# A change to a kernel

A Trainium2 kernel in Tile. Each change is traced through the code before it is run; then its result is given, and at the end why.

## The inputs

From the reference program:

~~~python
kernel_name = 'mk_gnn_resnorm_d4_gnn_r32_29bca6'
~~~

The reference program's inputs, by name, type and shape:

~~~text
x: float32 [3125, 128]
src: int32 [100000]
dst: int32 [100000]
edge_attr_32: float32 [100000, 32]
edge_attr_64: float32 [100000, 64]
edge_weight: float32 [100000]
L0_gnn_msg_w1: float32 [320, 128]
L0_gnn_msg_b1: float32 [128]
L0_gnn_ln1_g: float32 [128]
L0_gnn_ln1_b: float32 [128]
L0_gnn_msg_w2: float32 [128, 128]
L0_gnn_msg_b2: float32 [128]
L0_gnn_upd_w1: float32 [256, 128]
L0_gnn_upd_b1: float32 [128]
L0_gnn_ln2_g: float32 [128]
L0_gnn_ln2_b: float32 [128]
L0_gnn_upd_w2: float32 [128, 128]
L0_gnn_upd_b2: float32 [128]
L1_gnn_beta: float32 [1]
L1_gnn_eps: float32 [1]
L2_gnn_W1: float32 [160, 256]
L2_gnn_b1: float32 [256]
L2_gnn_g1: float32 [256]
L2_gnn_be1: float32 [256]
L2_gnn_W2: float32 [256, 128]
L2_gnn_b2: float32 [128]
L2_gnn_Wu: float32 [256, 128]
L2_gnn_bu: float32 [128]
L2_gnn_gu: float32 [128]
L2_gnn_beu: float32 [128]
L3_gnn_W: float32 [128, 256]
L3_gnn_b: float32 [128]
~~~

## The kernel

This version passes the check below. Parts that the changes do not touch are left out, as marked.

~~~python
from contextlib import ExitStack
from itertools import chain, count
import numpy as np
import concourse.bass as bass
import concourse.tile as tile
from concourse import mybir
from concourse.bass import ds
from concourse._compat import with_exitstack
F32 = mybir.dt.float32
BF = mybir.dt.bfloat16
I32 = mybir.dt.int32
I16 = mybir.dt.int16
F16 = mybir.dt.float16
AF = mybir.ActivationFunctionType
OP = mybir.AluOpType
AX = mybir.AxisListType
N = 3125
E = 100000
D = 128
NW = 25
NP = NW * 128
NPX = NP + 128
NT = 782
LAST = E - 128 * (NT - 1)
NG = 98
HT = 4
# ... lines 27 to 35 stand in the diff
BIG = float(2.0 ** 100)
def bc(ap, n=128):
    return bass.AP(tensor=ap.tensor, offset=ap.offset, ap=[[0, n]] + [list(a) for a in ap.ap[1:]])
def mid(ap, n):
    return ap[:, None, :].to_broadcast([ap.shape[0], n, ap.shape[1]])
def last(ap, n):
    return ap[:, :, None].to_broadcast([ap.shape[0], ap.shape[1], n])
def pn(t):
    return LAST if t == NT - 1 else 128
def half_tiles(h):
    return range(h * HT, min(NT, h * HT + HT))
def pair_tiles(q):
    return range(2 * q, min(NT, 2 * q + 2))
class Plan:
    LAG = {"pe": 150, "dve": 127, "act": 200, "pool": 200, "sp": 2200}
    def __init__(self):
# ... lines 52 to 77 left out
def gnn_kernel(ctx, tc, a, out):
    nc = tc.nc
    ctx.enter_context(tc.manual_schedule())
    V, S, T, G, SP = nc.vector, nc.scalar, nc.tensor, nc.gpsimd, nc.sync
    def pool(name, bufs=1, space=None, stack=ctx):
        kw = {} if space is None else {"space": space}
        return stack.enter_context(tc.tile_pool(name=name, bufs=bufs, **kw))
    P = pool("persist")
    DR = pool("dram", space=bass.MemoryType.DRAM)
# ... lines 87 to 90 left out
    ea3 = DR.tile([4, 32, NT * 128], BF, name="ea3")
    ohd = DR.tile([128, NH * HT, WIN], F32, name="ohd")
    penrow = DR.tile([NG, 1024], BF, name="penrow")
    erow = DR.tile([NG, 1024], F32, name="erow")
    ohld = DR.tile([128, NA * HT, 128], F32, name="ohld")
    lrow = DR.tile([NG, 1024], BF, name="lrow")
    accd = [DR.tile([NPX, D + 1], F32, name=f"accd{k}") for k in range(NACC)]
    def flat(d, c0, n, p=128):
        return bass.AP(tensor=d.tensor, offset=d.offset + c0, ap=[[0, p], [1, n]])
# ... lines 100 to 103 left out
    iota_col = P.tile([128, 1], F32, name="iota_col")
    G.iota(iota_col, pattern=[[1, 1]], base=0, channel_multiplier=1, allow_small_or_imprecise_dtypes=True)
    ident = P.tile([128, 128], F32, name="ident")
    V.tensor_scalar(ident, ji, 0.0, None, op0=OP.is_equal)
# ... lines 108 to 122 left out
    def window_bases():
        held = {}
        def base(h):
            g = h // 8
            if g not in held:
                held.clear()
                n = min(8, NH - g * 8)
# ... lines 130 to 135 left out
        live = [chain(*it) if isinstance(it, list) else it for it in its]
# ... lines 137 to 142 left out
        yield V.tensor_scalar(v, var, eps, None, op0=OP.add)
        yield V.tensor_scalar(r.bitcast(I32), v.bitcast(I32), -0.5, 1597463007.0, op0=OP.mult, op1=OP.add)
        yield V.tensor_tensor(t, r, r, op=OP.mult)
        yield V.scalar_tensor_tensor(t, t, -0.1875, v, op0=OP.mult, op1=OP.mult)
        yield V.scalar_tensor_tensor(r, t, 0.5625, r, op0=OP.add, op1=OP.mult)
        yield V.tensor_tensor(t, r, r, op=OP.mult)
        yield V.scalar_tensor_tensor(t, t, 64.0 / 9.0, v, op0=OP.mult, op1=OP.mult)
        yield V.scalar_tensor_tensor(t, t, -10.0 / 3.0, t, op0=OP.add, op1=OP.mult)
        yield V.scalar_tensor_tensor(r, t, 5.0, r, op0=OP.add, op1=OP.mult)
    def rstd(pl, var, k, newton, p=128, eps=EPS):
# ... lines 153 to 191 left out
    xT = P.tile([128, NP], F32, name="xT")
# ... lines 193 to 201 left out
    baserow = P.tile([1, NH], I32, name="baserow")
    basep = P.tile([128, NH], F32, name="basep")
# ... lines 204 to 209 left out
    ones3 = P.tile([3, 128], BF, name="ones3")
# ... lines 211 to 216 left out
    def prologue():
        with ExitStack() as st:
            W = pool("setup", stack=st)
            wk = pool("setup2", bufs=3, stack=st)
            PT = pool("pt", bufs=2, space=bass.MemoryType.PSUM, stack=st)
            PW = pool("pw", bufs=3, space=bass.MemoryType.PSUM, stack=st)
            PM = pool("pm", bufs=2, space=bass.MemoryType.PSUM, stack=st)
# ... lines 224 to 243 left out
            based = W.tile([128, NH], I32, name="based")
# ... lines 245 to 283 left out
            for g, i0, k in groups:
# ... lines 285 to 290 left out
                def take(h=h, k=k, sl=sl):
                    S.activation(xT[:, sl], h["pt"][:, :k].rearrange("p i d -> p (i d)"), AF.Copy)
                a0 = pl.add("pe", k * 400, turn, l_x[(i0 + 4) // 8], R.get(("pt", g - 2)))
                a1 = R["pt", g] = pl.add("act", 520, take, a0)
                ends = []
                for j0 in range(0, k, 2):
                    jn = min(2, k - j0)
                    def product(h=h, i0=i0, j0=j0, jn=jn):
# ... lines 299 to 301 left out
                        for j in range(jn):
                            w = slice((i0 + j0 + j) * 128, (i0 + j0 + j + 1) * 128)
                            T.matmul(t[:, j].rearrange("p a d -> p (a d)"), xT[:, w], Wab.rearrange("p a d -> p (a d)"),
# ... lines 305 to 307 left out
                    def second(h=h, j0=j0, jn=jn):
                        S.activation(h["tw"][:, j0:j0 + jn, 1], h["pp", j0][:, :jn, 1], AF.Copy)
                    b0 = pl.add("pe", jn * 640, product, a1, o_w, R.get(("pp", npp - 3)), ends[-1] if ends else None,
                                R.get(("end", g - 2)))
                    b1_ = pl.add("act", 290, second, b0)
# ... lines 313 to 320 left out
            junk = W.tile([NG, 1024], BF, name="junk")
# ... lines 322 to 324 left out
            def spans():
                V.tensor_tensor(bad[:, 1:3], dst_r[:, 511:1024:512], dst_r[:, 0:1024:512], op=OP.subtract)
                V.tensor_scalar(room, iota_col[:NG], NA / 2.0, float(WIN - WA), op0=OP.is_ge, op1=OP.mult)
                V.tensor_scalar(room, room, WA - 1.0, None, op0=OP.add)
# ... lines 329 to 341 left out
            basef = W.tile([128, NH], F32, name="basef")
            def relative():
                full = (NH - 1) * HT
                V.tensor_tensor(rel[:, :full].rearrange("p (g t) -> p g t", t=HT),
                                dst_f[:, :full].rearrange("p (g t) -> p g t", t=HT),
                                last(basef[:, :NH - 1], HT), op=OP.subtract)
                V.tensor_scalar(rel[:, full:], dst_f[:, full:], basef[:, NH - 1:NH], None, op0=OP.subtract)
            o = dve(200, lambda: V.tensor_copy(basef, based), l_bd)
            dve(200, lambda: V.tensor_scalar(basep, basef, iota_col, None, op0=OP.add), o)
# ... lines 351 to 353 left out
            o1 = dve(60, lambda: V.tensor_scalar(spare, iota_col, float(NP), None, op0=OP.add))
# ... lines 355 to 385 left out
            def weights_e2():
                for wr in wrs:
                    S.activation(wr[64:128], mid(w1e[64:128], 2), AF.Copy)
# ... lines 389 to 400 left out
            def powers():
                for t, sg in ((pw, -1.0), (pwi, 1.0)):
                    pe = wk.tile([128, 1], F32, name="pe")
                    V.tensor_scalar(pe, iota_col, sg * 8388608.0, (127.0 - sg * 63.0) * 8388608.0, op0=OP.mult, op1=OP.add)
                    V.tensor_copy(t.bitcast(I32), pe)
            def constants():
                V.tensor_scalar(iota_p1, iota_row[:, :NW], 1.0, None, op0=OP.add)
                V.tensor_scalar(ident16, ji, 0.0, None, op0=OP.is_equal)
# ... lines 409 to 465 left out
    def edges0():
        window_base = window_bases()
        with ExitStack() as st2:
            LD = pool("ld0", bufs=5, stack=st2)
            GP = pool("g0", bufs=5, stack=st2)
            OH = pool("oh0", bufs=2, stack=st2)
            YB = pool("y0", bufs=1, stack=st2)
            SM = pool("s0", bufs=3, stack=st2)
# ... lines 474 to 485 left out
            LDS, GS, O1, HS, YS, RS, PSF, PCS = {}, {}, {}, {}, {}, {}, {}, {}
            OL, GM, VI, DD, VS, RR, IX = {}, {}, {}, {}, {}, {}, {}
# ... lines 488 to 505 left out
            def gather(q):
                gt = GP.tile([128, 2, 2 * D], F32, name="gt")
# ... lines 508 to 511 left out
            def one_hots(h):
                dsts, srcs, er, oe, _ = LDS[h]
                ts = half_tiles(h)
                k, t0 = len(ts), ts[0]
                eq = OH.tile([128, HT, 128], F32, name="eq", bufs=5)
                oh = OH.tile([128, HT, WIN], F32, name="oh", bufs=5)
# ... lines 518 to 522 left out
            def hot_lane(h):
                ts = half_tiles(h)
                k = len(ts)
                sq = OH.tile([128, HT, 128], F32, name="sq")
                for j, t in enumerate(ts):
                    S.activation(sq[:, j, :], iota_row, AF.Square, bias=nl_f[:, t:t + 1])
                ohl = OH.tile([128, HT, 128], F32, name="ohl")
                S.activation(ohl[:, :k], sq[:, :k], AF.Relu, bias=ones_col, scale=-1.0)
                OL[h] = ohl
                if h < NA:
                    SP.dma_start(ohld[:, ts[0]:ts[-1] + 1], ohl[:, :k])
            def maxima(h):
                ts = half_tiles(h)
                k, t0 = len(ts), ts[0]
                er, eq = LDS.pop(h)[2], O1[h][1]
                gm = SM.tile([128, HT], F32, name="gm", bufs=6)
                df = SM.tile([128, HT], F32, name="df")
                GM[h] = (gm, df)
# ... lines 541 to 543 left out
                yield V.tensor_tensor(df[:, :k], e_c[:, t0:t0 + k], gm[:, :k], op=OP.subtract)
# ... lines 545 to 548 left out
            def hidden(q):
                h, o = divmod(q, 2)
                oe, wr = LDS[h][3:5]
                gt = GS.pop(q)
                ph = PH.tile([128, 2, 2 * D], F32, name="ph")
                for j in range(len(pair_tiles(q))):
                    c = o * 256 + j * 128
                    T.matmul(ph[:, j, :], ident, gt[:, j, :], start=True, stop=False)
                    for k in range(2):
                        T.matmul(ph[:, j, k * D:(k + 1) * D], oe[:, c:c + 128], wr[:, 1 - k], start=False, stop=(k == 1))
                HS[q] = ph
            def squares(q):
                ph = HS[q]
# ... lines 562 to 564 left out
                for j in range(len(pair_tiles(q))):
                    for k in range(2):
                        S.activation(jscr, ph[:, j, k * D:(k + 1) * D], AF.Square, scale=D ** -0.5,
                                     accum_out=VS[h][:, 2 * o + j, k:k + 1])
            def newton(h):
                k = len(half_tiles(h)) * 2
                var = VS.pop(h).rearrange("p a b -> p (a b)")[:, :k]
# ... lines 572 to 574 left out
            def clipped(q):
                h, o = divmod(q, 2)
                ph, r = HS.pop(q), RR[h]
# ... lines 578 to 584 left out
            def sums(q):
                h, o = divmod(q, 2)
                oh, eq = O1[h]
                y = YS.pop(q)
                if o == 0:
                    PSF[h] = PF.tile([128, 2 * WIN], F32, name="psf")
                psf = PSF[h]
                t0, t1 = half_tiles(h)[0], half_tiles(h)[-1]
                pc = PC.tile([128, 2, D + 3], F32, name="pc")
                for j, t in enumerate(pair_tiles(q)):
                    p = pn(t)
                    jj = 2 * o + j
                    T.matmul(psf[:, 0:WIN], y[:p, j, 0:D], oh[:p, jj, :], start=(t == t0), stop=(t == t1))
# ... lines 598 to 601 left out
                if pair_tiles(q)[-1] == t1:
                    for t in half_tiles(h):
                        p = pn(t)
                        T.matmul(psf[0:1, WIN:2 * WIN], ones_col[:p], oh[:p, t - t0, :], start=(t == t0), stop=(t == t1))
                PCS[q] = pc
            def rows_out(q):
                pc = PCS.pop(q)
# ... lines 609 to 612 left out
                ts = pair_tiles(q)
                if pn(ts[-1]) == 128:
                    S.activation(rows[:, 2 * o:2 * o + 2], pc, AF.Copy)
                else:
                    V.memset(rows, 0.0)
                    for j, t in enumerate(ts):
                        S.activation(rows[:pn(t), 2 * o + j, :], pc[:pn(t), j, :], AF.Copy)
            def entries(h):
                ts = half_tiles(h)
                k, t0 = len(ts), ts[0]
                rows, gm = RS[h], GM.pop(h)[0]
# ... lines 624 to 628 left out
                oi = OH.tile([128, HT, NW], F32, name="oi")
                vi = OH.tile([128, HT, 2, NW], F32, name="vi")
# ... lines 631 to 635 left out
                yield V.tensor_tensor(oi[:, :k], mid(iota_p1, k), last(i1[:, :k], NW), op=OP.is_equal)
# ... lines 637 to 646 left out
            def spread(h):
                ohl, vi = OL.pop(h), VI.pop(h)
                pm = pms[h % 2]
                for j, t in enumerate(half_tiles(h)):
# ... lines 651 to 653 left out
            def raise_max(h):
                k = len(half_tiles(h))
                pm = pms[h % 2]
                mx = SM.tile([128, NW], F32, name="mx")
                dd = OH.tile([128, HT + 1, NW], F32, name="dd")
# ... lines 659 to 664 left out
            def exp_max(h):
                k = len(half_tiles(h))
                S.activation(DD[h][:, :k + 1], DD[h][:, :k + 1], AF.Exp)
            def add_sums(h):
                k = len(half_tiles(h))
                pm, dd = pms[h % 2], DD.pop(h)
# ... lines 671 to 673 left out
            def add_window(h):
                psf = PSF.pop(h)
                b = window_base(h)
                yield V.tensor_tensor(accT[:, 0, ds(b, WIN)], accT[:, 0, ds(b, WIN)], psf[:, 0:WIN], op=OP.add)
                yield V.tensor_tensor(cntrow[:, ds(b, WIN)], cntrow[:, ds(b, WIN)], psf[0:1, WIN:2 * WIN], op=OP.add)
            def at(f, i, n):
                return f(i) if 0 <= i < n else iter(())
            for q in range(-8, NQ + 13):
                h, o = divmod(q, 2)
                if o == 0:
                    at(load, h + 4, NH)
# ... lines 685 to 690 left out
                if o == 0:
                    at(exp_max, h - 5, NH)
                at(rows_out, q - 5, NQ)
                at(squares, q, NQ)
                if o == 0:
                    at(hot_lane, h - 3, NH)
                    weave(at(newton, h - 1, NH),
                          [at(add_window, h - 3, NH), at(clipped, q - 3, NQ), at(one_hots, h + 1, NH)],
                          [at(add_sums, h - 5, NH)])
                else:
                    weave([at(entries, h - 3, NH), at(raise_max, h - 4, NH)],
                          [at(clipped, q - 3, NQ), at(maxima, h, NH)])
                at(sums, q - 4, NQ)
                if o == 0:
                    at(spread, h - 4, NH)
    def softmax_sums():
        GT = 8
        with ExitStack() as st2:
            LD = pool("ld0s", bufs=5, stack=st2)
            OH = pool("oh0s", bufs=3, stack=st2)
            PL = pool("pl0s", bufs=3, space=bass.MemoryType.PSUM, stack=st2)
            PT = pool("pt0s", bufs=2, space=bass.MemoryType.PSUM, stack=st2)
            PS = pool("ps0s", bufs=1, space=bass.MemoryType.PSUM, stack=st2)
            m3 = LD.tile([128, 3, NW], BF, name="m3", bufs=1)
# ... lines 715 to 721 left out
            pss = PS.tile([128, 2 * NW], F32, name="pss")
            ident_bf = LD.tile([128, 128], BF, name="ident_bf", bufs=1)
            V.tensor_copy(ident_bf, ident)
            L, A, B, C = {}, {}, {}, {}
            def span(g):
                return range(g * GT, min(NT, g * GT + GT))
            def load(g):
                n = len(span(g)) * 128
                lT = LD.tile([128, 1024], I32, name="lT")
                SP.dma_start(lT[:, :n], flat(a["src_r"], g * 1024, n))
                L[g] = lT
            def hot(g):
                n = len(span(g)) * 128
                olT = OH.tile([128, 1024], BF, name="olT")
                lT = L.pop(g)
                V.tensor_scalar(lT[:, :n], lT[:, :n], 127, None, op0=OP.bitwise_and)
                V.tensor_scalar(olT[:, :n], lT[:, :n], iota_col, None, op0=OP.is_equal)
                L[g] = olT
            def look(g):
                k = len(span(g))
                olT = L.pop(g)
                pl = PL.tile([128, GT, NW], F32, name="pl")
# ... lines 744 to 746 left out
                pt = PT.tile([128, GT, 128], BF, name="pt")
                for j in range(k):
                    T.transpose(pt[:, j, :], olT[:, j * 128:(j + 1) * 128], ident_bf)
                A[g] = (pl, pt)
            def turn(g):
                k = len(span(g))
                pl, pt = A[g]
                ohl = OH.tile([128, GT, 128], F16, name="ohl", bufs=4)
                S.activation(ohl[:, :k], pt[:, :k], AF.Copy)
                A[g] = pl
                B[g] = ohl
            def logits(g):
                k, t0 = len(span(g)), g * GT
                ohi = OH.tile([128, GT, NW], F32, name="ohi")
                V.tensor_tensor(ohi[:, :k], mid(iota_p1, k), last(ip1[:, t0:t0 + k], NW), op=OP.is_equal)
                mm = OH.tile([128, GT, NW], F32, name="mm")
                V.tensor_tensor(mm[:, :k], A.pop(g)[:, :k], ohi[:, :k], op=OP.mult)
                me = OH.tile([128, GT], F32, name="me")
# ... lines 765 to 768 left out
            def spread(g):
                k, t0 = len(span(g)), g * GT
                ohi = C.pop(g)
                hl = OH.tile([128, 2, GT], F16, name="hl")
                V.tensor_copy(hl[:, 0, :k], p_c[:, t0:t0 + k])
                V.tensor_tensor(hl[:, 1, :k], p_c[:, t0:t0 + k], hl[:, 0, :k], op=OP.subtract)
                vp = OH.tile([128, GT, 2, NW], F16, name="vp")
# ... lines 776 to 778 left out
            def sums(g):
                ohl, vp = B.pop(g), C.pop(g)
# ... lines 781 to 784 left out
            def at(f, i):
                if 0 <= i < NG:
                    f(i)
            for g in range(-4, NG + 3):
                at(load, g + 4)
                at(hot, g + 1)
                at(look, g)
                at(turn, g)
                at(sums, g - 2)
# ... lines 794 to 799 left out
    def nodes0(nh, m3, key, iota_k, niota):
        with ExitStack() as st2:
            NB = pool("nb0", stack=st2)
            wk = pool("nw0", bufs=4, stack=st2)
            PT = pool("nt0", bufs=1, space=bass.MemoryType.PSUM, stack=st2)
            PK = pool("nk0", bufs=1, space=bass.MemoryType.PSUM, stack=st2)
            PU = pool("nu0", bufs=3, space=bass.MemoryType.PSUM, stack=st2)
            PZ = pool("nz0", bufs=1, space=bass.MemoryType.PSUM, stack=st2)
            PO = pool("no0", bufs=2, space=bass.MemoryType.PSUM, stack=st2)
            rsum = NB.tile([128, NW], F32, name="rsum")
            li = NB.tile([NA // 2, 1024], I32, name="li")
            lb = NB.tile([NA // 2, 1024], BF, name="lb")
            mr = NB.tile([128, NW], F32, name="mr")
            kf = NB.tile([128, NW * WA], F32, name="kf")
            SP.dma_start(li, a["src_r"][0:NA // 2])
            G.iota(kf, pattern=[[1, NW * WA]], base=WA, channel_multiplier=0, allow_small_or_imprecise_dtypes=True)
# ... lines 816 to 822 left out
            pl.add("sp", 100, lambda: SP.dma_start(lrow[0:NA // 2], lb), o)
            pl.add("dve", 460, lambda: V.scalar_tensor_tensor(key, ip1[:, :NA * HT], float(WA), rel[:, :NA * HT],
# ... lines 825 to 832 left out
            for g, i0, k in groups:
# ... lines 834 to 857 left out
                def first(h=h, i0=i0, k=k):
                    h["pu"] = t = PU.tile([128, GW, D], F32, name="pu")
                    for j in range(k):
                        w = slice((i0 + j) * 128, (i0 + j + 1) * 128)
                        T.matmul(t[:, j], xT[:, w], U1[:, 0, :], start=True, stop=False)
                        T.matmul(t[:, j], accT[:, 0, w], WU, start=False, stop=False)
                        T.matmul(t[:, j], tot2[:, w], rows0, start=False, stop=True)
                def squares(h=h, k=k):
                    h["var"] = v = wk.tile([128, GW], F32, name="var")
                    sq = wk.tile([128, D], F32, name="sq")
                    for j in range(k):
                        S.activation(sq, h["pu"][:, j], AF.Square, scale=D ** -0.5, accum_out=v[:, j:j + 1])
                def normal(h=h, k=k):
                    h["z"] = z = wk.tile([128, GW, D], F32, name="z")
                    for j in range(k):
                        S.activation(z[:, j], h["pu"][:, j], AF.Copy, scale=h["r"][:, j:j + 1])
# ... lines 874 to 877 left out
                def relu(h=h, k=k):
                    h["rT"] = t = wk.tile([128, GW, D], F32, name="rT")
                    S.activation(t[:, :k], h["pz"][:, :k], AF.Relu, scale=g2c, bias=b2c)
                def second(h=h, i0=i0, k=k):
# ... lines 882 to 887 left out
                def roots(h=h, k=k):
                    h["sd"] = t = wk.tile([128, 2, GW], F32, name="sd")
                    S.activation(t[:, 0, :k], h["mv"][:, :k, 1], AF.Sqrt, bias=eps_c)
                    S.activation(t[:, 1, :k], h["mv"][:, :k, 1], AF.Sqrt, scale=float(D))
# ... lines 892 to 903 left out
                def rows(h=h, i0=i0, k=k):
# ... lines 905 to 908 left out
                    S.activation(t[:, :, D], mtab[:, i0:i0 + k], AF.Copy)
# ... lines 910 to 924 left out
                b0 = pl.add("pe", k * 430, second, a9, R.get(("po", g - 2)))
# ... lines 926 to 928 left out
                b3 = pl.add("dve", 75, lambda it=it, f=scales: (it.update(i=f()), next(it["i"])), b2)
                for _ in range(4):
                    b3 = pl.add("dve", 75, lambda it=it: next(it["i"]), b3)
                b4 = pl.add("dve", k * 300, rows, b3)
                b5 = R["po", g] = pl.add("dve", k * 260, layer_norm, b4)
                R["end", g] = pl.add("sp", 100, store, b4, b5)
            pl.run()
            G.memset(accT[:, 0], 0.0)
    def edges1(steps, nh, m3, key, iota_k, niota):
        base_a, base_g = window_bases(), window_bases()
        with ExitStack() as st2:
            GP = pool("g1", bufs=6, stack=st2)
            OH = pool("oh1", bufs=4, stack=st2)
            LA = pool("la1", bufs=4, stack=st2)
            OA = pool("oa1", bufs=3, stack=st2)
# ... lines 944 to 955 stand in the diff
            CW = NT * 32
            def part(c):
                return c * 512, min(512, CW - c * 512)
            def split_load(c):
                c0, n = part(c)
                XS[c] = SPL.tile([128, 512], F32, name="xe")
                SP.dma_start(XS[c][:, :n], ea_in[:, c0:c0 + n])
            def split(c):
                c0, n = part(c)
                x = XS.pop(c)
                o = SPL.tile([128, 4, 512], BF, name="xo")
                S.activation(o[:, 0, :n], x[:, :n], AF.Copy)
                S.activation(o[:, 3, :n], o[:, 0, :n], AF.Copy)
                V.tensor_tensor(x[:, :n], x[:, :n], o[:, 0, :n], op=OP.subtract)
                S.activation(o[:, 1, :n], x[:, :n], AF.Copy)
                V.tensor_tensor(o[:, 2, :n], x[:, :n], o[:, 1, :n], op=OP.subtract)
                SP.dma_start(ea_out[:, :, c0:c0 + n], o[:, :, :n])
            def gather(h):
                gt = GP.tile([128, HT, D + 1], F32, name="gt")
                for j, t in enumerate(half_tiles(h)):
                    G.indirect_dma_start(out=gt[:, j, :], out_offset=None, in_=tab1,
                                         in_offset=bass.IndirectOffsetOnAxis(ap=src_i[:, t:t + 1], axis=0))
                A[h] = gt
            def one_hots(h):
                ts = half_tiles(h)
                k, t0 = len(ts), ts[0]
                oh = OH.tile([128, HT, WIN], F32, name="oh")
                V.tensor_tensor(oh[:, :k], mid(iota_row[:, :WIN], k), last(rel[:, t0:t0 + k], WIN), op=OP.is_equal)
                SP.dma_start(ohd[:, t0:t0 + k], oh[:, :k])
                return oh
            def weights(h):
                ts = half_tiles(h)
                k, t0 = len(ts), ts[0]
                df = OH.tile([128, HT], F32, name="df")
# ... lines 990 to 1001 stand in the diff
                    T.matmul(psf, gt[:p, j, 0:D], ow[:p, j, :], start=(t == ts[0]), stop=(t == ts[-1]))
                PSF[h] = psf
            def add_window(h):
# ... lines 1005 to 1018 stand in the diff
                pl = PL.tile([128, HT, NW], F32, name="pl")
                for j in range(HT):
                    for q in range(3):
                        T.matmul(pl[:, j], ot[:, j * 128:(j + 1) * 128], m3[:, q], start=(q == 0), stop=(q == 2))
                PS[h] = pl
            def probs(h):
                t0 = h * HT
                pl = PS.pop(h)
                hi = OA.tile([128, HT, NW], F32, name="hi")
                V.tensor_tensor(hi, mid(iota_p1, HT), last(ip1[:, t0:t0 + HT], NW), op=OP.is_equal)
                V.tensor_tensor(hi, hi, pl, op=OP.mult)
                p = OA.tile([128, HT], F32, name="p")
                V.tensor_reduce(p, hi, axis=AX.X, op=OP.add)
                V.tensor_tensor(p, e_c[:, t0:t0 + HT], p, op=OP.subtract)
                S.activation(p, p, AF.Exp)
                p16 = OA.tile([128, HT], F16, name="p16")
                S.activation(p16, p, AF.Copy, scale=16384.0)
                p1 = OA.tile([128, HT], F32, name="p1")
                S.activation(p1, p16, AF.Copy)
                PS[h] = (p, p1)
            def rests(h):
                p, p1 = PS[h]
                p2 = OA.tile([128, HT], F32, name="p2")
                V.scalar_tensor_tensor(p2, p, 16384.0, p1, op0=OP.mult, op1=OP.subtract)
# ... lines 1043 to 1049 stand in the diff
                    kk = KA.tile([128, NW * WA], F16, name="kk", bufs=6)
                    V.tensor_scalar(kk, iota_k, key[:, t:t + 1], None, op0=OP.is_equal)
                    w1 = KA.tile([128, 128], F16, name="w1", bufs=8)
                    V.tensor_scalar(w1, niota, nl_f[:, t:t + 1], p1[:, j:j + 1], op0=OP.is_equal, op1=OP.mult)
                    w2 = KA.tile([128, 128], F16, name="w2", bufs=8)
                    S.activation(w2, ol[:, j], AF.Copy, scale=p2[:, j:j + 1])
                    KS[h].append((kk, w1, w2))
                one_hots(h)
            def pairs(h):
                pa = PA.tile([128, 2, 512], F32, name="pa")
                for j, (kk, w1, w2) in enumerate(KS.pop(h)):
                    for q, w in enumerate((w1, w2)):
                        for c, (i0, i1) in enumerate(chunks):
                            T.matmul(pa[:, c, 0:(i1 - i0) * WA], w, kk[:, i0 * WA:i1 * WA],
                                     start=(j == 0 and q == 0), stop=(j == HT - 1 and q == 1))
                AS[h] = pa
# ... lines 1066 to 1080 stand in the diff
            def add_a(g):
                ps = QS.pop(g)
                for o in range(GA):
                    b = base_a(g * GA + o)
                    V.tensor_tensor(accT[:, 0, ds(b, WA)], accT[:, 0, ds(b, WA)], ps[:, o * WA:(o + 1) * WA], op=OP.add)
# ... lines 1086 to 1108 stand in the diff
                if s_ % 2 == 0 and 0 <= c * 512 < CW:
                    split_load(c)
                if s_ % 2 == 1 and c >= 1 and (c - 1) * 512 < CW:
                    split(c - 1)
            assert not XS
    def nodes1(w1, b1x):
        with ExitStack() as st2:
            wk = pool("nw1", bufs=4, stack=st2)
            PT = pool("nt1", bufs=2, space=bass.MemoryType.PSUM, stack=st2)
            PX = pool("nx1", bufs=2, space=bass.MemoryType.PSUM, stack=st2)
            PP = pool("np1", bufs=3, space=bass.MemoryType.PSUM, stack=st2)
            pl, R, H, npp = Plan(), {}, {}, 0
            for g, i0, k in groups:
                sl = slice(i0 * 128, (i0 + k) * 128)
                h = H[g] = {}
                def turn(h=h, i0=i0, k=k):
# ... lines 1125 to 1140 left out
                def take_x(h=h, k=k, sl=sl):
                    S.activation(xT[:, sl], h["px"][:, :k].rearrange("p i d -> p (i d)"), AF.Copy)
# ... lines 1143 to 1150 left out
                for j0 in range(0, k, 2):
                    jn = min(2, k - j0)
                    def product(h=h, i0=i0, j0=j0, jn=jn):
# ... lines 1154 to 1156 left out
                        for j in range(jn):
                            w = slice((i0 + j0 + j) * 128, (i0 + j0 + j + 1) * 128)
                            T.matmul(t[:, j], xT[:, w], w1, start=True, stop=False)
                            T.matmul(t[:, j], ones3, b1x, start=False, stop=True)
                    def high(h=h, j0=j0, jn=jn):
                        S.activation(h["tw"][:, j0:j0 + jn, 0], h["pp", j0][:, :jn], AF.Copy)
# ... lines 1163 to 1175 left out
    def three_rows(pl, wk, name, row, n):
        r, m = (wk.tile([3, n], F32, name=q) for q in ("tr_r", "tr_m"))
        q = wk.tile([3, n], BF, name="tr_q")
# ... lines 1179 to 1186 left out
        x = pl.tile([3, n], BF, name=name)
        V.tensor_copy(x, m)
        return x
    def weights2(stk, stk1, done):
        WP = pool("w2", stack=stk)
        wk = pool("wk2", stack=stk1)
        pw = pool("pw2", space=bass.MemoryType.PSUM, stack=stk1)
# ... lines 1194 to 1214 left out
        g1 = load_row(WP, "l2_g1", 2 * D)
# ... lines 1216 to 1228 left out
        V.tensor_reduce(m1, pb, axis=AX.X, op=OP.max)
# ... lines 1230 to 1238 left out
        V.tensor_scalar(epss, sc, sc, EPS, op0=OP.mult, op1=OP.mult)
        yield
        Rb = WP.tile([128, 2, 2 * D], BF, name="Rb")
        wb = wk.tile([128, 2 * D], BF, name="wb")
# ... lines 1243 to 1246 left out
        V.tensor_tensor(wr, W1b, wb, op=OP.subtract)
# ... lines 1248 to 1250 left out
        V.tensor_tensor(wr, wr, wb, op=OP.subtract)
# ... lines 1252 to 1298 left out
        V.scalar_tensor_tensor(rell, rel, 1.0, rell, op0=OP.add, op1=OP.mult)
# ... lines 1300 to 1302 left out
        for c in range(0, 1024, n):
# ... lines 1304 to 1308 left out
            pen, penb = wk.tile([NG, n], F32, name="pen"), wk.tile([NG, n], BF, name="penb")
# ... lines 1310 to 1314 left out
    def edges2(g1, be1, W1b, Rb, epss):
        window_base = window_bases()
        with ExitStack() as st2:
            GP = pool("g2", bufs=5, stack=st2)
            OH = pool("oh2", bufs=8, stack=st2)
            SM = pool("s2", bufs=4, stack=st2)
            PH = pool("ph2", bufs=3, space=bass.MemoryType.PSUM, stack=st2)
            PF = pool("pf2", bufs=2, space=bass.MemoryType.PSUM, stack=st2)
            jscr = SM.tile([128, 2 * D], F32, name="jscr", bufs=1)
            LDS, GS, OS, HS, XS, PSF = {}, {}, {}, {}, {}, {}
            def load(h):
                n = len(half_tiles(h)) * 128
                LDS[h] = GP.tile([128, 512], BF, name="ea")
                SP.dma_start(LDS[h][:, :n], ea3.rearrange("k r e -> (k r) e")[:, h * 512:h * 512 + n])
                OS[h] = OH.tile([128, HT, WIN], F32, name="oh")
                k = len(half_tiles(h))
                SP.dma_start(OS[h][:, :k], ohd[:, h * HT:h * HT + k])
            def gather(h):
                gt = GP.tile([128, HT, 4 * D], F16, name="gt")
                for j, t in enumerate(half_tiles(h)):
                    G.indirect_dma_start(out=gt[:, j, :], out_offset=None, in_=tab2,
                                         in_offset=bass.IndirectOffsetOnAxis(ap=src_i[:, t:t + 1], axis=0))
                GS[h] = gt
            def hidden(h):
                eaT = LDS.pop(h)
                gt = GS.pop(h)
                ph = PH.tile([128, HT, 2 * D], F32, name="ph")
                for j in range(len(half_tiles(h))):
                    for q in range(2):
                        T.matmul(ph[:, j, :], eaT[:, j * 128:(j + 1) * 128], Rb[:, q], start=(q == 0), stop=False)
                    T.matmul(ph[:, j, :], ident16, gt[:, j, 0:2 * D], start=False, stop=False)
                    T.matmul(ph[:, j, :], ident16, gt[:, j, 2 * D:4 * D], start=False, stop=True)
                HS[h] = ph
            def squares(h):
                var = SM.tile([128, HT], F32, name="var")
                for j in range(len(half_tiles(h))):
                    S.activation(jscr, HS[h][:, j, :], AF.Square, scale=(2 * D) ** -0.5, accum_out=var[:, j:j + 1])
                HS[h] = (HS[h], var)
            def newton(h):
                ph, var = HS[h]
                k = len(half_tiles(h))
                v, r, t = (SM.tile([128, HT], F32, name=n)[:, :k] for n in ("nv", "nr", "nt"))
                HS[h] = (ph, r)
                return rsqrt(r, var[:, :k], epss, v, t)
            def scaled(h):
                ph, r = HS.pop(h)
                xh = SM.tile([128, HT, 2 * D], F32, name="xh")
                k = len(half_tiles(h))
# ... lines 1363 to 1367 left out
            def gelus(h):
                xh = XS[h]
                for j in range(0, len(half_tiles(h)), 2):
                    S.activation(xh[:, j:j + 2], xh[:, j:j + 2], AF.Gelu)
            def sums(h):
                xh, oh = XS.pop(h), OS.pop(h)
                ts = half_tiles(h)
                psf = PF.tile([128, 2, WIN], F32, name="psf")
                for q in range(2):
                    for j, t in enumerate(ts):
                        p = pn(t)
                        T.matmul(psf[:, q], xh[:p, j, q * D:(q + 1) * D], oh[:p, j, :],
                                 start=(t == ts[0]), stop=(t == ts[-1]))
                PSF[h] = psf
            def add_window(h):
                psf = PSF.pop(h)
                b = window_base(h)
                yield V.tensor_tensor(accT[:, :, ds(b, WIN)], accT[:, :, ds(b, WIN)], psf, op=OP.add)
            def at(f, i):
                return f(i) if 0 <= i < NH else iter(())
            for s_ in range(-4, NH + 5):
                at(load, s_ + 3)
                at(gather, s_ + 3)
                at(hidden, s_)
                at(sums, s_ - 3)
                weave(at(newton, s_ - 1), [at(scaled, s_ - 2), at(add_window, s_ - 4)])
                at(squares, s_)
                at(gelus, s_ - 2)
    def nodes2(R3, Wu, rows2, gu, beu, W3, b3x):
        with ExitStack() as st2:
            wk = pool("nw2", bufs=5, stack=st2)
            PU = pool("nu2", bufs=4, space=bass.MemoryType.PSUM, stack=st2)
            PX = pool("nx2", bufs=2, space=bass.MemoryType.PSUM, stack=st2)
            PP = pool("np2", bufs=2, space=bass.MemoryType.PSUM, stack=st2)
            pl, R, H, npp = Plan(), {}, {}, 0
            for g, i0, k in groups:
                sl = slice(i0 * 128, (i0 + k) * 128)
                h = H[g] = {}
                def first(h=h, i0=i0, k=k):
                    h["pu"] = t = PU.tile([128, GW, D], F32, name="pu")
                    for j in range(k):
                        w = slice((i0 + j) * 128, (i0 + j + 1) * 128)
                        T.matmul(t[:, j], xT[:, w], Wu[:, 0], start=True, stop=False)
# ... lines 1411 to 1413 left out
                def squares(h=h, k=k):
                    h["var"] = v = wk.tile([128, GW], F32, name="var")
                    sq = wk.tile([128, D], F32, name="sq")
                    for j in range(k):
                        S.activation(sq, h["pu"][:, j], AF.Square, scale=D ** -0.5, accum_out=v[:, j:j + 1])
# ... lines 1419 to 1438 left out
                def take_x(h=h, k=k, sl=sl):
                    S.activation(xT[:, sl], h["px"][:, :k].rearrange("p i d -> p (i d)"), AF.Copy)
# ... lines 1441 to 1453 left out
                for j0 in range(0, k, 2):
                    jn = min(2, k - j0)
                    def product(h=h, i0=i0, j0=j0, jn=jn):
# ... lines 1457 to 1459 left out
                        for j in range(jn):
                            w = slice((i0 + j0 + j) * 128, (i0 + j0 + j + 1) * 128)
                            p2 = t[:, j].rearrange("p a d -> p (a d)")
                            T.matmul(p2, xT[:, w], W3.rearrange("p a d -> p (a d)"), start=True, stop=False)
                            T.matmul(p2, ones3, b3x, start=False, stop=True)
                    def messages(h=h, j0=j0, jn=jn):
                        S.activation(h["tw"][:, j0:j0 + jn], h["pp", j0][:, :jn, 1], AF.Copy)
# ... lines 1467 to 1480 left out
    def edges3(rell):
        window_base = window_bases()
        with ExitStack() as st2:
            LD = pool("ld3", bufs=4, stack=st2)
            GP = pool("g3", bufs=5, stack=st2)
            OH = pool("oh3", bufs=3, stack=st2)
            PH = pool("ph3", bufs=2, space=bass.MemoryType.PSUM, stack=st2)
            PB = pool("pb3", bufs=2, space=bass.MemoryType.PSUM, stack=st2)
            PF = pool("pf3", bufs=3, space=bass.MemoryType.PSUM, stack=st2)
# ... lines 1490 to 1492 left out
            LDS, GS, SC, OS, RW, PSF = {}, {}, {}, {}, {}, {}
            def load(h):
                n = len(half_tiles(h)) * 128
                pr = LD.tile([128, 512], BF, name="pr")
                SP.dma_start(pr[:, :n], flat(penrow, h * 512, n))
                LDS[h] = pr
            def gather(h):
                gt = GP.tile([128, HT, D], F32, name="gt")
                for j, t in enumerate(half_tiles(h)):
                    G.indirect_dma_start(out=gt[:, j, :], out_offset=None, in_=tab3,
                                         in_offset=bass.IndirectOffsetOnAxis(ap=src_i[:, t:t + 1], axis=0))
                GS[h] = gt
            def turn(h):
                gt = GS.pop(h)
                ph = PH.tile([128, 512], F32, name="ph")
                for j in range(len(half_tiles(h))):
                    T.transpose(ph[:, j * 128:(j + 1) * 128], gt[:, j, :], ident)
                GS[h] = ph
            def scan(h):
                nonlocal state
                ts = half_tiles(h)
                k, t0 = len(ts), ts[0]
                n = k * 128
                sc = OH.tile([128, 512], F32, name="sc", bufs=4)
                V.tensor_tensor_scan(sc[:, :n], LDS.pop(h)[:, :n], GS.pop(h)[:, :n], state, OP.add, OP.max)
                state = sc[:, n - 1:n]
                oh = OH.tile([128, HT, WIN], F32, name="oh")
                V.tensor_tensor(oh[:, :k], mid(iota_row[:, :WIN], k), last(rell[:, t0:t0 + k], WIN), op=OP.is_equal)
                SC[h] = sc
                OS[h] = oh
            def back(h):
                sc = SC.pop(h)
                k = len(half_tiles(h))
# ... lines 1526 to 1531 left out
            def pick(h):
                rw, oh = RW.pop(h), OS.pop(h)
                ts = half_tiles(h)
# ... lines 1535 to 1539 left out
            def add_window(h):
                b = window_base(h)
                V.tensor_tensor(accT[:, 0, ds(b, WIN)], accT[:, 0, ds(b, WIN)], PSF.pop(h), op=OP.add)
            def at(f, i):
                if 0 <= i < NH:
                    f(i)
# ... lines 1546 to 1590 left out
        return bass.AP(tensor=name.tensor, offset=name.offset, ap=[[0, 1], [1, NG * 1024]])[:, ds(t * 128, 128)]
# ... lines 1592 to 1595 left out
    def fetch(pl, name, tab, w, c, dt=F32):
# ... lines 1597 to 1609 left out
    def gen0():
        with ExitStack() as st2:
            K = pool("gk0", stack=st2)
            B = pool("gb0", stack=st2)
            PS = pool("gp0", space=bass.MemoryType.PSUM, stack=st2)
# ... lines 1615 to 1620 left out
            def body(t, n):
# ... lines 1622 to 1646 left out
                for e in range(n):
                    s_ = V.value_load(sr[:, e:e + 1], min_val=0, max_val=NP - 1)
# ... lines 1649 to 1661 left out
    def gen1():
        with ExitStack() as st2:
            B = pool("gb1", stack=st2)
            PS = pool("gp1", space=bass.MemoryType.PSUM, stack=st2)
# ... lines 1666 to 1679 left out
    def gen2(g1, be1, W1b, Rb, epss):
        with ExitStack() as st2:
            B = pool("gb2", stack=st2)
            PS = pool("gp2", space=bass.MemoryType.PSUM, stack=st2)
# ... lines 1684 to 1706 left out
    def gen3():
        with ExitStack() as st2:
            B = pool("gb3", stack=st2)
            PS = pool("gp3", space=bass.MemoryType.PSUM, stack=st2)
# ... lines 1711 to 1722 left out
                m = B.tile([128, 512], F32, name="some")
# ... lines 1724 to 1803 left out
~~~

## The check

Each version is built for the chip and then run in the instruction-level simulator with its race detector on. The run must end, and the outputs must be finite and agree with the reference within bounds. A version can fail by a data race, a semaphore race, a deadlock, NaN or inf, wrong values, a read of memory that it has not written, or a refusal by the build. The simulator fills memory that was never written with NaN and refuses most reads of bytes that still belong to an earlier tile. Tile gives a tile its slot at its first write; tiles of one tag take their slots in the order in which the code first writes them, while other ready work may be reordered; a deadlock over slots is found when the kernel is built.

## Change 1, to the kernel above

~~~diff
--- before.py
+++ after.py
@@ -27,9 +27,9 @@
 NH = 196
 NQ = 391
 WIN = 64
-NA = 98
+NA = 100
 WA = 24
-GA = 2
+GA = 5
 HC = 13
 EPS = 1e-5
 NACC = 4
@@ -944,12 +944,12 @@
             KA = pool("ka1", bufs=10, stack=st2)
             SPL = pool("sp1", bufs=2, stack=st2)
             PA = pool("pa1", bufs=2, space=bass.MemoryType.PSUM, stack=st2)
-            PL = pool("pl1", bufs=1, space=bass.MemoryType.PSUM, stack=st2)
+            PL = pool("pl1", bufs=2, space=bass.MemoryType.PSUM, stack=st2)
             PF = pool("pf1", bufs=1, space=bass.MemoryType.PSUM, stack=st2)
             psx = PF.tile([128, 8, WIN], F32, name="psx")
             A, B, PSF = {}, {}, {}
             XS = {}
-            LS, HS, PS, KS, AS, AC, QS = {}, {}, {}, {}, {}, {}, {}
+            LS, OL, HS, PS, KS, AS, AC, QS, OW = {}, {}, {}, {}, {}, {}, {}, {}, {}
             chunks = ((0, HC), (HC, NW))
             ea_in = a["ea32T"].rearrange("r (c n) -> (r c) n", c=4)
             ea_out = ea3.rearrange("k r (c n) -> (r c) k n", c=4)
@@ -990,12 +990,15 @@
                 V.tensor_tensor(df[:, :k], e_c[:, t0:t0 + k], A[h][:, :k, D], op=OP.subtract)
                 S.activation(df[:, :k], df[:, :k], AF.Exp)
                 B[h] = (one_hots(h), df)
+            def weighted(h):
+                oh, df = B.pop(h)
+                ow = OH.tile([128, HT, WIN], F32, name="ow")
+                for j in range(len(half_tiles(h))):
+                    S.activation(ow[:, j], oh[:, j], AF.Copy, scale=df[:, j:j + 1])
+                OW[h] = ow
             def sums(h):
                 ts = half_tiles(h)
-                gt, (oh, df) = A.pop(h), B.pop(h)
-                ow = OH.tile([128, HT, WIN], F32, name="ow")
-                for j in range(len(ts)):
-                    S.activation(ow[:, j], oh[:, j], AF.Copy, scale=df[:, j:j + 1])
+                gt, ow = A.pop(h), OW.pop(h)
                 psf = psx[:, h % 4]
                 for j, t in enumerate(ts):
                     p = pn(t)
@@ -1005,14 +1008,14 @@
                 b = base_g(h)
                 V.tensor_tensor(accT[:, 0, ds(b, WIN)], accT[:, 0, ds(b, WIN)], PSF.pop(h), op=OP.add)
             def load_a(h):
-                lr = LA.tile([128, 512], BF, name="lr")
-                SP.dma_start(lr, flat(lrow, h * 512, 512))
-                ol = LA.tile([128, HT, 128], F32, name="ol")
-                SP.dma_start(ol, ohld[:, h * HT:h * HT + HT])
-                LS[h] = (lr, ol)
+                LS[h] = LA.tile([128, 512], BF, name="lr")
+                SP.dma_start(LS[h], flat(lrow, h * 512, 512))
+            def load_lanes(h):
+                OL[h] = LA.tile([128, HT, 128], F32, name="ol")
+                SP.dma_start(OL[h], ohld[:, h * HT:h * HT + HT])
             def hot_a(h):
                 ot = OA.tile([128, 512], BF, name="ot")
-                V.tensor_scalar(ot, LS[h][0], iota_col, None, op0=OP.is_equal)
+                V.tensor_scalar(ot, LS.pop(h), iota_col, None, op0=OP.is_equal)
                 HS[h] = ot
             def look(h):
                 ot = HS.pop(h)
@@ -1043,7 +1046,7 @@
                 PS[h] = (p1, p2)
             def keys(h):
                 p1, p2 = PS.pop(h)
-                ol = LS.pop(h)[1]
+                ol = OL.pop(h)
                 KS[h] = []
                 for j in range(HT):
                     t = h * HT + j
@@ -1066,15 +1069,14 @@
             def take(h):
                 g, o = divmod(h, GA)
                 if o == 0:
-                    n = NW * GA * WA
-                    AC[g] = xT[:, (g % 2) * n:(g % 2) * n + n].rearrange("p (i o w) -> p i o w", o=GA, w=WA)
+                    AC[g] = xT[:, :NW * GA * WA].rearrange("p (i o w) -> p i o w", o=GA, w=WA)
                 pa = AS.pop(h)
                 for c, (i0, i1) in enumerate(chunks):
                     S.activation(AC[g][:, i0:i1, o], pa[:, c, 0:(i1 - i0) * WA].rearrange("p (i w) -> p i w", w=WA), AF.Copy,
                                  scale=1.0 / 16384.0)
             def second(g):
                 at_ = AC.pop(g)
-                ps = psx[:, 4 + 2 * (g % 2):6 + 2 * (g % 2)].rearrange("p a b -> p (a b)")[:, :GA * WA]
+                ps = psx[:, 4:6].rearrange("p a b -> p (a b)")[:, :GA * WA]
                 for i in range(NW):
                     T.matmul(ps, nh[:, i, 0:D], at_[:, i].rearrange("p a b -> p (a b)"), start=(i == 0), stop=(i == NW - 1))
                 QS[g] = ps
@@ -1086,23 +1088,26 @@
             def at(f, i, n, m=0):
                 if m <= i < n:
                     f(i)
-            for s_ in range(-4, max(NA, NH - NA) + 7):
+            for s_ in range(-7, max(NA, NH - NA) + 7):
                 g = NA + s_
                 at(gather, g + 4, NH, NA)
-                at(load_a, s_ + 4, NA)
-                at(look, s_ + 2, NA)
+                at(load_a, s_ + 7, NA)
+                at(load_lanes, s_ + 3, NA)
+                at(look, s_ + 4, NA)
                 at(pairs, s_, NA)
-                at(rests, s_ + 1, NA)
-                at(hot_a, s_ + 3, NA)
-                at(probs, s_ + 2, NA)
-                at(take, s_, NA)
+                at(sums, g - 2, NH, NA)
+                if s_ % GA == 1:
+                    at(second, s_ // GA - 1, NA // GA)
+                at(add_window, g - 3, NH, NA)
+                if s_ % GA == 2:
+                    at(add_a, s_ // GA - 1, NA // GA)
+                at(hot_a, s_ + 5, NA)
+                at(take, s_ - 1, NA)
+                at(probs, s_ + 3, NA)
                 at(weights, g, NH, NA)
+                at(weighted, g - 1, NH, NA)
+                at(rests, s_ + 2, NA)
                 at(keys, s_ + 1, NA)
-                at(sums, g - 1, NH, NA)
-                at(add_window, g - 2, NH, NA)
-                if s_ % GA == 0:
-                    at(second, s_ // GA - 1, NA // GA)
-                    at(add_a, s_ // GA - 2, NA // GA)
                 c = s_ // 2
                 if s_ >= 4:
                     next(steps, None)
~~~

### Trace

1. The hunks in order.
 - Constants: NA 98→100, GA 2→5. This touches `ohld`, `key`, `li`/`lb`, the `room` test and the loop bounds.
 - Pools and dicts: `pl1` goes from 1 to 2 PSUM buffers; dicts `OL` and `OW` are added.
 - `weighted` is split out of `sums`: tag `ow`, ACT work.
 - `load_a` is split into `load_a` (tag `lr`) and `load_lanes` (tag `ol`); `hot_a` now pops `LS`.
 - `keys` pops `OL`.
 - `take` and `second` use one copy of the `xT` scratch and one slice, `psx[:, 4:6]`.
 - The loop starts at -7, and its calls are reordered and shifted.

2. Constants. 100/5 = 20 groups with no remainder. `NA // 2` is 50 rows, so `li` is [50,1024] and `lrow[0:NA // 2]` covers 100×512 entries, exactly what `flat(lrow, h * 512, 512)` reads up to h = 99. `ohld` has 400 tiles, and `hot_lane` writes it for `h < NA`. In `spans`, `NA / 2.0` is 50, so windows 98 and 99 are now tested against WA = 24. The bounds agree.

3. Does the scratch fit? 25×5×24 = 3000 columns of `xT`, which has 3200. `at_[:, i]` is 120 contiguous columns. `psx[:, 4:6]` holds 128 columns, of which 120 are used. Window slices 0 to 3 stay with `psx[:, h % 4]`. Both sit in one 2 KiB bank.

4. Two accumulation groups share that bank. The Trainium skill's PSUM page says that a first matmul clears the bank's written bits and not its data, and that a group still open would lose its partial sum. `sums` issues its whole group, and `second` then issues its 25 matmuls from start to stop; both are on TensorE, where matmuls start and complete in program order. No group is open when the other starts, so finished data remains.

5. Is the single `xT` copy overwritten early? Group 0 is taken at s_ = 1..5 (`take(s_ - 1)`). At s_ = 6, 6 % 5 = 1, so `second(0)` runs; further down the same iteration, `take(5)` rewrites slot o = 0. The read precedes the write in the code, and `xT` is a tile, so the write waits. Middle: group 9 is taken at 46..50 and consumed at 51, ahead of `take(50)`. Last: group 19 is taken at 96..100 and consumed at 101. The loop runs to 106.

6. The single product slice: `second(0)` at s_ = 6, `add_a(0)` at 7, `second(1)` at 11. The last `add_a(19)` is at 102. For negative s_, `s_ // GA - 1` is negative and `at` skips it. `base_a` is still asked for 0, 1, 2, … in order, so clearing `held` costs nothing.

7. First trip of path A for h = 0: `load_a` at -7, `hot_a` at -5, `look` at -4, `probs` and `load_lanes` at -3, `rests` at -2, `keys` at -1, `pairs` at 0, `take` at 1. Every dict entry is set before it is popped. `LS[h]` is now a tile, and `hot_a` reads the whole of it.

8. Slots by code order on path A.
 - `lr`: h = s_+5..s_+7, three of 4.
 - `ol`: s_+1..s_+3, three of 4.
 - `pl`: `look(s_ + 4)` precedes `probs(s_ + 3)`, two of 2.
 - `pa`: `pairs(s_)` precedes `take(s_ - 1)`, two of 2.
 - `p1`: `probs(s_ + 3)` while s_+2 and s_+1 are alive, three of 3.
 - `p2`: two of 3.
 - `ot`: `look(s_ + 4)` reads before `hot_a(s_ + 5)` writes, so one is enough.
 - `kk` and the weights: `pairs(s_)` reads before `keys(s_ + 1)`; 4 at a time in 6 and 8.

9. Slots on the gather path. `oh` is written by `weights(g)` and by `keys`. At `weights(g)`, oh(g-1), the last `keys` copy and the new one make three of 4. `ow` is written after the previous `sums`. `gt` is the tight one: `gather(g + 4)` comes first in the iteration and `sums(g - 2)` later, so g-2..g+4 is seven tiles against `GP = pool("g1", bufs=6`. Before, it was six.

10. Does the seventh `gt` lock? At s_ = 2, `gather(106)` wants the slot of tile 100, whose last reader is `sums(100)`, written later in that iteration. The wait sits on GpSimd's DMA issue. `sums(100)` needs `OW[100]`, made at s_ = 1 from tile 100, and TensorE's earlier work, `look(6)` and `pairs(2)`. These hang on SP loads, DVE and ACT of earlier trips and on no gather above 102. Tiles of tag `gt` are still first written in order, 100 to 106, and other ready work may go on. No cycle closes through the printed lines: the gather just starts later. It would lock only if slots were handed out in strict global code order, and how `manual_schedule` treats this is not printed.

11. New ACT work: `weighted(g - 1)` reads `oh` and `df` in SBUF, with a per-partition scale as before. It is written at g-1 by `weights`, one trip earlier. For h = 195 there are two tiles, and `ow[:p, j]` reads only those. `sums` uses `psx[:, h % 4]`; `add_window(g - 3)` frees a slice long before it returns four windows later. Its last call, h = 195, is at s_ = 98.

12. PSUM space in `edges1`: `pa` is 4 KiB per buffer, 2 banks × 2 = 4; `pl` 2; `psx` 1. That is seven of eight. `pw2` from `weights2` lives at the same time with one buffer; its tile lines are left out, so whether it needs one bank or more cannot be seen.

13. The `ea` split: CW = 25024, so c runs to 48. The last load is at s_ = 96 and the last split at 99, inside the range, so `assert not XS` holds. `next(steps, None)` is called 103 times instead of 101.

14. Weighing. Races, stale reads, values and bounds all close. The riskiest new access is `take` reusing the only `xT` scratch; the `second` call placed above `take` at `s_ % GA == 1` closes it. The remaining doubts are seven live `gt` tiles in six slots, which could surface as a build-time deadlock, and the eighth PSUM bank. Neither is shown to fail, so a pass is forecast, with D as the main alternative.

Verdict before the run: it passes the check (chance of passing: 63 in 100).

### Result

The version passed the check.

## Why change 1 passed

A near version deadlocked:

~~~text
DeadlockException: Deadlock detected!
Tile pl_32598 (needed by I-32599, InstMatmult from kernel.py::1025) is waiting for a slot of tag 'pl' (without tag= or offset=, a tile's tag is its name) of pool 'pl1' (bufs=1); all of that tag's slots are held by pl_32490.
Tile gt_32581 (needed by I-32584, InstDMACopy from kernel.py::976) is waiting for a slot of tag 'gt' (without tag= or offset=, a tile's tag is its name) of pool 'g1' (bufs=6); all of that tag's slots are held by gt_32114, gt_32157, gt_32202, gt_32274, gt_32371, gt_32473.
If the tiles on a line above must be live at the same time, raise bufs= for their tag or give some of them another tag.
[cut]
~~~

From that version to this one:

~~~diff
--- before.py
+++ after.py
@@ -945,5 +945,5 @@
             SPL = pool("sp1", bufs=2, stack=st2)
             PA = pool("pa1", bufs=2, space=bass.MemoryType.PSUM, stack=st2)
-            PL = pool("pl1", bufs=1, space=bass.MemoryType.PSUM, stack=st2)
+            PL = pool("pl1", bufs=2, space=bass.MemoryType.PSUM, stack=st2)
             PF = pool("pf1", bufs=1, space=bass.MemoryType.PSUM, stack=st2)
             psx = PF.tile([128, 8, WIN], F32, name="psx")
~~~

The riskiest place is `pl`. The new order calls `at(look, s_ + 4, NA)` before `at(probs, s_ + 3, NA)`, so two `pl` tiles overlap; `PL = pool("pl1", bufs=2` holds both.

The near version differs only there, with `bufs=1`. Counting the added instructions against the gaps between the six held `gt` ids (43, 45, 72, 97, 102, then 108 to `gt_32581`) places the stop likely at s_ = 3, with tiles 101 to 106 held and 107 waiting. `look(7)` on TensorE wants the slot of `pl_32490`, read by `probs(6)` on VectorE. Ahead of `probs(6)` there stands `add_window(100)`, new on this trip. It reads `psx`, whose one bank `sums(101)` writes earlier in the code. Tile orders two engines on one bank of a tensor even at different columns, so `add_window(100)` waits for `sums(101)`, which stands behind `look(7)` on TensorE. That is a cycle. The bank rule is Tile's own, the slot wait is the message's; the middle links are likely, since the message is cut.

The `gt` line follows: 107 needs the slot of 101, whose last reader is `sums(101)`. With two `pl` slots, `look(7)` proceeds and all drains.

The trace in hindsight. The forecast was right. Step 8 decided it with "two of 2" for `pl`, but only as a count: no step shows that one slot would close a cycle through `add_window` and the shared `psx` bank. Step 10 gave its care to `gt`; its finding there holds, since the passing version also calls for a seventh `gt` tile before the last read of the oldest of six, and that tile only waits for its slot, and the near message's `gt` wait is a consequence.

The result settles both doubts of step 14: the seventh `gt` tile does not deadlock, and PSUM space suffices with `pw2`, whose tile lines are left out. Step 10's remark on `manual_schedule` was left open. The run of the check says nothing of the chip (not run).

To carry over. When a reorder puts a PSUM tile's next producer before the previous tile's reader, count two slots, and follow the reader's queue: an earlier instruction there may wait, through a shared bank, on work behind that producer.
